# A change to a kernel

A Trainium2 kernel in raw Bass. Each change is traced through the code before it is run; then its result is given, and at the end why.

## The inputs

From the reference program:

~~~python
kernel_name = 'mk_decoder_preln_d2_seqx_r8_81ce50'
~~~

The reference program's inputs, by name, type and shape:

~~~text
x: float32 [8, 256, 128]
ctx_1024: float32 [8, 1601, 128]
L0_attn_gamma: float32 [128]
L0_attn_beta: float32 [128]
L0_attn_W_in: float32 [128, 256]
L0_attn_conv_w: float32 [3, 1, 128]
L0_attn_conv_b: float32 [128]
L0_attn_W_xp: float32 [128, 64]
L0_attn_W_Bg: float32 [128, 16]
L0_attn_W_Cg: float32 [128, 16]
L0_attn_W_dt: float32 [64, 128]
L0_attn_b_dt: float32 [128]
L0_attn_W_Bp: float32 [16, 128]
L0_attn_W_Cp: float32 [16, 128]
L0_attn_A: float32 [128]
L0_attn_D_skip: float32 [128]
L0_attn_W_out: float32 [128, 128]
L0_xattn_w_q: float32 [128, 128]
L0_xattn_b_q: float32 [128]
L0_xattn_w_k: float32 [128, 128]
L0_xattn_b_k: float32 [128]
L0_xattn_w_v: float32 [128, 128]
L0_xattn_b_v: float32 [128]
L0_xattn_w_0: float32 [128, 128]
L0_xattn_b_0: float32 [128]
L0_ffn_wqkv: float32 [2, 128, 1536]
L0_ffn_q_scale: float32 [2, 64]
L0_ffn_k_scale: float32 [2, 64]
L0_ffn_wo: float32 [2, 512, 128]
L0_ffn_ln_g: float32 [2, 128]
L0_ffn_ln_b: float32 [2, 128]
L0_ffn_w1: float32 [2, 128, 682]
L0_ffn_b1: float32 [2, 682]
L0_ffn_w2: float32 [2, 341, 128]
L0_ffn_b2: float32 [2, 128]
L1_attn_Wq: float32 [128, 128]
L1_attn_bq: float32 [128]
L1_attn_Wk: float32 [128, 128]
L1_attn_bk: float32 [128]
L1_attn_Wv: float32 [128, 128]
L1_attn_bv: float32 [128]
L1_xattn_Wq: float32 [128, 16, 64]
L1_xattn_bq: float32 [16, 64]
L1_xattn_Wk: float32 [128, 16, 64]
L1_xattn_bk: float32 [16, 64]
L1_xattn_Wv: float32 [128, 16, 64]
L1_xattn_bv: float32 [16, 64]
L1_xattn_Wo: float32 [16, 64, 128]
L1_xattn_bo: float32 [128]
L1_ffn_weights: float32 [128, 128]
L1_ffn_scale: float32 [128]
L1_ffn_bias: float32 [128]
~~~

## The kernel

This version passes the check below. Parts that the changes do not touch are left out, as marked.

~~~python
from contextlib import ExitStack
import concourse.bass as bass
from concourse import mybir
F32 = mybir.dt.float32
BF16 = mybir.dt.bfloat16
I32 = mybir.dt.int32
ALU = mybir.AluOpType
ACT = mybir.ActivationFunctionType
AX = mybir.AxisListType
P = 128
BANK = 512
EPS = 1e-5
def wait(eng, sem, value):
    if not isinstance(value, int) or value > 0:
        eng.wait_ge(sem, value)
class Order:
    def __init__(self, eng, sem):
        self.eng, self.sem, self.n = eng, sem, 0
    def done(self, ins):
        self.n += 1
        ins.then_inc(self.sem, 1)
        self.eng.wait_ge(self.sem, self.n)
class Stage:
    def __init__(self, nc, ctx, sems, name):
        self.nc, self.ctx, self.sems, self.name = nc, ctx, sems, name
    def sb(self, name, shape, dt=F32):
        return self.ctx.enter_context(self.nc.sbuf_tensor(f"{self.name}_{name}", shape, dt))
    def sem(self, name):
        return self.sems.new(f"{self.name}_{name}")
class Semaphores:
    def __init__(self, nc, ctx):
        self.nc, self.ctx, self.held = nc, ctx, []
# ... lines 33 to 38 left out
            def _(sp):
                for sem in self.held:
                    sp.sem_clear(sem)
def column(ap):
    return ap.rearrange("(p o) -> p o", o=1)
# ... lines 44 to 55 left out
def norm_scalar(act, st, var_ready, std_ready, count):
    act.wait_ge(var_ready, count)
    act.activation(st[:, 1, :], st[:, 1, :], ACT.Sqrt).then_inc(std_ready, 1)
# ... lines 59 to 62 left out
        zeroed, made = s.sem("zeroed"), s.sem("made")
        block = ctx.enter_context(nc.Block())
        @block.sync
        def _(sp):
            sp.dma_start(g.x[:, :, :], d["x"].rearrange("b (t p) c -> p (b t) c", p=P)).then_inc(x_loaded, 16)
            sp.wait_ge(x_loaded, 16)
# ... lines 69 to 88 left out
def scan_stage(nc, g, d):
    tokens = g.x.shape[1] * P
    T = tokens // P
# ... lines 92 to 95 left out
        hn = s.sb("hn", [P, T, P])
        sq = s.sb("sq", [P, T, P])
        st = s.sb("st", [P, 3, T])
        hT = s.sb("hT", [P, tokens])
# ... lines 100 to 102 left out
        low = s.sb("low", [112, tokens])
# ... lines 104 to 116 left out
        loaded, gap_zeroed = s.sem("loaded"), s.sem("gap_zeroed")
        var_ready, std_ready = s.sem("var_ready"), s.sem("std_ready")
        hn_ready, hn_transposed, hT_ready = s.sem("hn_ready"), s.sem("hn_transposed"), s.sem("hT_ready")
# ... lines 120 to 122 left out
        v_product, bm_product, cm_product = s.sem("v_product"), s.sem("bm_product"), s.sem("cm_product")
        v_ready, e_ready, u_ready, log_ready = s.sem("v_ready"), s.sem("e_ready"), s.sem("u_ready"), s.sem("log_ready")
        delta_ready, dA_ready = s.sem("delta_ready"), s.sem("dA_ready")
        gated_ready, out_product = s.sem("gated_ready"), s.sem("out_product")
        dve_order, act_order = s.sem("dve_order"), s.sem("act_order")
        LOADS = 15
        ps = g.ps
        lo, hi = ps[:, 0:tokens], ps[:, tokens:2 * tokens]
        block = ctx.enter_context(nc.Block())
# ... lines 132 to 148 left out
        def _(pool):
            pool.memset(w_low[:, :], 0.0).then_inc(gap_zeroed, 1)
# ... lines 151 to 242 left out
HEADS = 16
BATCHES = 8
TILES = 16
KEYS = 1601
KT = (KEYS + P - 1) // P
TAIL = KEYS - (KT - 1) * P
SPLIT = ((0, 401), (401, 400), (801, 400), (1201, 400))
# ... lines 250 to 252 left out
    whole = (KT - 1) * P
# ... lines 254 to 262 left out
        block = ctx.enter_context(nc.Block())
# ... lines 264 to 266 left out
        def _(sp):
            for b in range(BATCHES):
                wait(sp, transposed[1], 2 * b - 2)
                load_context(sp, d, b, raw[b % 2], raw_loaded[b % 2])
# ... lines 271 to 289 left out
        def _(act):
            copies(act, 0, lambda o, i: act.activation(o, i, ACT.Copy))
        @block.vector
        def _(dve):
            copies(dve, 1, dve.tensor_copy)
def transpose_tokens(g, pe, src, base, done):
    for t in range(TILES):
        last = pe.transpose(g.ps[:, base + t * P:base + (t + 1) * P], src[:, t, :], g.ident[:, :])
    last.then_inc(done, 1)
def cross_stage(nc, g, d, name, q_name, k_name, v_name, o_name, scale, merged):
    def weight(n):
        low, up = f"{name}_w_{n}", f"{name}_W{n}"
        return d[low] if low in d else d[up]
    def bias(n):
        low, up = f"{name}_b_{n}", f"{name}_b{n}"
# ... lines 305 to 308 left out
    wq, wk, wv = (columns(weight(n)) for n in (q_name, k_name, v_name))
# ... lines 310 to 312 left out
        so = Stage(nc, ctx, g.sems, name)
# ... lines 314 to 316 left out
        hT = so.sb("hT", [P, TILES * P])
# ... lines 318 to 323 left out
            heads_out = so.sb("heads_out", [P, TILES, HEADS * dh])
# ... lines 325 to 330 left out
        rows = s.sb("rows", [P, TILES, P])
# ... lines 332 to 337 left out
        block = ctx.enter_context(nc.Block())
# ... lines 339 to 351 left out
        def _(pe):
            pe.wait_ge(gathered, 16)
            transpose_tokens(g, pe, rows, 0, rows_transposed)
            pe.wait_ge(rowsT_ready, 1)
            pe.wait_ge(w_loaded, 32)
            for t in range(TILES):
                last = pe.matmul(g.ps[:, (TILES + t) * P:(TILES + t + 1) * P], rowsT[:, t * P:(t + 1) * P], wo_sb[:, :],
                                 start=True, stop=True)
            last.then_inc(product_done, 1)
        @block.scalar
        def _(act):
            act.wait_ge(rows_transposed, 1)
            act.activation(rowsT[:, :], g.ps[:, 0:TILES * P], ACT.Copy).then_inc(rowsT_ready, 1)
        @block.vector
        def _(dve):
            dve.wait_ge(w_loaded, 32)
            dve.tensor_tensor(heads_out[:, :, :], heads_out[:, :, :],
                              bv_rows[:, :].unsqueeze(1).to_broadcast([P, TILES, P]), ALU.add).then_inc(biased, 1)
            dve.wait_ge(product_done, 1)
            dve.tensor_tensor(g.x[:, :, :], g.x[:, :, :],
                              g.ps[:, TILES * P:2 * TILES * P].rearrange("p (t c) -> p t c", c=P), ALU.add)
def fold_weights(nc, g, name, A, B, cb, hT, scale, merged, wq, wk, wv, wo, bq, bk, bv, bo):
    nb = wq.shape[1] // P
    per = HEADS // nb
    dh = P // per
    with ExitStack() as ctx:
        s = Stage(nc, ctx, g.sems, name + "_fold")
        hn = s.sb("hn", [P, TILES, P])
        sq = s.sb("sq", [P, TILES, P])
        st = s.sb("st", [P, 3, TILES])
# ... lines 382 to 394 left out
        loaded, rows_made = s.sem("loaded"), s.sem("rows_made")
        var_ready, std_ready = s.sem("var_ready"), s.sem("std_ready")
        hn_ready, hn_transposed, hT_ready = s.sem("hn_ready"), s.sem("hn_transposed"), s.sem("hT_ready")
# ... lines 398 to 401 left out
        dve_order, pool_order = s.sem("dve_order"), s.sem("pool_order")
        ps = g.ps
        LOADS = 3 + 1 + 3 * nb + 1
        SUMS = 2 * BANK
        CB = 3 * BANK
        block = ctx.enter_context(nc.Block())
        @block.sync
        def _(sp):
            for i, w in enumerate((wq, wk, wv)):
                sp.dma_start(raw[:, i, :], w).then_inc(loaded, 16)
            sp.dma_start(wo_sb[:, :, :], wo.rearrange("(j p) c -> p j c", p=P)).then_inc(loaded, 16)
            for i, b in enumerate((bq, bk, bv)):
                for j in range(nb):
                    sp.dma_start(bcol[:, i, j:j + 1], column(b[j * P:(j + 1) * P])).then_inc(loaded, 16)
            sp.dma_start(bo_rows[:, :], bo.partition_broadcast(P)).then_inc(loaded, 16)
        @block.gpsimd
        def _(pool):
            order = Order(pool, pool_order)
            order.done(pool.memset(head_rows[:, :], 1.0))
            order.done(pool.memset(ones[:, :], 1.0))
            order.done(pool.affine_select(out=head_rows[:, :], in_=head_rows[:, :], compare_op=ALU.is_ge, fill=0.0,
                                          base=0, pattern=[[-dh, per]], channel_multiplier=1))
            pool.affine_select(out=head_rows[:, :], in_=head_rows[:, :], compare_op=ALU.is_ge, fill=0.0,
                               base=dh - 1, pattern=[[dh, per]], channel_multiplier=-1).then_inc(rows_made, 1)
# ... lines 426 to 511 left out
def cross_heads(nc, g, d, name, A, B, cb, hT, dest, width):
    with ExitStack() as ctx:
        s = Stage(nc, ctx, g.sems, name + "_heads")
# ... lines 515 to 519 left out
        mixed = s.sb("mixed", [P, 2 * P])
        peak = s.sb("peak", [P, 2, 3])
        shift = s.sb("shift", [P, 2])
        total = s.sb("total", [P, 2, 2, 2])
        inverse = s.sb("inverse", [P, 2, 2])
        kv_loaded = [s.sem(f"kv_loaded{i}") for i in range(2)]
        a_copied, q_product, q_ready = s.sem("a_copied"), s.sem("q_product"), s.sem("q_ready")
        scores_ready, parts_ready, peak_ready = s.sem("scores_ready"), s.sem("parts_ready"), s.sem("peak_ready")
        shift_ready, exp_done = s.sem("shift_ready"), s.sem("exp_done")
# ... lines 529 to 532 left out
        sums_ready, inverse_ready = s.sem("sums_ready"), s.sem("inverse_ready")
        ps = g.ps
        score = ps[:, 0:4 * BANK].rearrange("p (k n) -> p k n", n=BANK)
        tbank = [ps[:, (4 + i) * BANK:(5 + i) * BANK] for i in range(2)]
        mix = ps[:, 6 * BANK:6 * BANK + 2 * P]
# ... lines 538 to 542 left out
        block = ctx.enter_context(nc.Block())
# ... lines 544 to 556 left out
        def _(sp):
            for b in range(BATCHES):
                wait(sp, mix_product, HEADS * (b - 1))
                load_context(sp, d, b, kv[b % 2], kv_loaded[b % 2])
        @block.gpsimd
        def _(pool):
            with pool.Fori(0, BATCHES) as b:
                with pool.Fori(0, HEADS) as h:
                    pool.wait_ge(q_ready, b * HEADS + h)
                    pool.tensor_copy(a_head[:, :], A[:, :, :].rearrange("p h c -> p (h c)")[
                        :, bass.ds(h * (P + 1), P + 1)]).then_inc(a_copied, 1)
# ... lines 568 to 640 left out
        def copy_groups(eng, side, copy, n, k, q):
# ... lines 642 to 644 left out
            for j in (side, side + 2):
                t0, w = GROUPS[j]
                rows = P if j < 3 else TAIL
# ... lines 648 to 651 left out
        def _(act):
# ... lines 653 to 667 left out
            def step(b, h, k, slot, before):
                n = b * HEADS + h
                act.wait_ge(q_product, n + 1)
                act.activation(qT[k][:, :], q_ps, ACT.Identity, bias=a_head[:, P:P + 1]).then_inc(q_ready, 1)
# ... lines 672 to 682 left out
        def _(dve):
            def shifts(b, h, n, q):
# ... lines 685 to 688 left out
                dve.tensor_reduce(peak[:, q, 1:2], score[:, 1:4, 0:400], AX.XY, ALU.max).then_inc(parts_ready, 1)
                cb_u = cbf[:, bass.ds((b * 2 + q) * HEADS + h, 1)]
                dve.wait_ge(parts_ready, u + 1)
                dve.scalar_tensor_tensor(out=peak[:, q, 2:3], in0=peak[:, q, 0:1], scalar=peak[:, q, 1:2], in1=cb_u,
                                         op0=ALU.max, op1=ALU.add).then_inc(peak_ready, 1)
                dve.wait_ge(peak_ready, u + 1)
                dve.tensor_tensor(shift[:, q:q + 1], cb_u, peak[:, q, 2:3], ALU.subtract).then_inc(shift_ready, 1)
            def inverses(n, k):
                dve.wait_ge(exp_done, n * 4 + 4)
                dve.tensor_tensor(inverse[:, k, :], total[:, k, :, 0], total[:, k, :, 1], ALU.add).then_inc(sums_ready, 1)
                dve.wait_ge(sums_ready, n + 1)
                dve.reciprocal(inverse[:, k, :], inverse[:, k, :]).then_inc(inverse_ready, 1)
            def add_output(n, k, b, h):
                dve.wait_ge(out_product, n + 1)
                dve.wait_ge(inverse_ready, n + 1)
                for q in range(2):
                    if width == P:
                        rows = xf[:, bass.ds((b * 2 + q) * P, P)]
                        ins = dve.scalar_tensor_tensor(out=rows, in0=out_ps[:, q * P:(q + 1) * P],
                                                       scalar=inverse[:, k, q:q + 1], in1=rows, op0=ALU.mult,
                                                       op1=ALU.add)
                    else:
                        ins = dve.tensor_scalar(xf[:, bass.ds((b * 2 + q) * P + h * width, width)],
                                                out_ps[:, q * P:q * P + width], inverse[:, k, q:q + 1], None, ALU.mult)
                ins.then_inc(out_added, 1)
            def step(b, h, k, slot, before):
                n = b * HEADS + h
                if before >= 1:
                    copy_groups(dve, 1, dve.tensor_copy, n - 1, 1 - k, 1)
                shifts(b, h, n, 0)
                if before >= 1:
                    inverses(n - 1, 1 - k)
                if before >= 2:
                    if isinstance(h, int):
                        add_output(n - 2, k, b - 1, (h - 2) % HEADS)
                    else:
                        add_output(n - 2, k, b, h - 2)
                copy_groups(dve, 1, dve.tensor_copy, n, k, 0)
                shifts(b, h, n, 1)
            walk(dve, step)
            copy_groups(dve, 1, dve.tensor_copy, LAST, 1, 1)
# ... lines 730 to 735 stand in the diff
    c = i * BANK
    pe.matmul(g.ps[:, c:c + SPAN], g.identb[:, :], mask[:, :], start=True, stop=False, skip_group_check=True)
    pe.matmul(g.ps[:, c:c + P], q_tile(0), k_tiles(1), start=False, stop=False, skip_group_check=True)
    return pe.matmul(g.ps[:, c + P:c + SPAN], q_tile(1), k_tiles(2), start=False, stop=True, skip_group_check=True)
def slot_peaks(dve, g, half, peaks):
    banks = g.ps[:, half * 4 * BANK:(half + 1) * 4 * BANK].rearrange("p (i n) -> p i n", n=BANK)
    s = slice(4 * half, 4 * half + 4)
    dve.tensor_reduce(peaks[:, 0, s], banks[:, :, 0:P], AX.X, ALU.max, negate=True)
    return dve.tensor_reduce(peaks[:, 1, s], banks[:, :, P:SPAN], AX.X, ALU.max, negate=True)
def slot_exps(act, g, i, probs, peaks, sums, scale):
    c = i * BANK
    act.activation(probs[:, i, 0:P], g.ps[:, c:c + P], ACT.Exp, bias=peaks[:, 0, i:i + 1], scale=scale(0),
                   accum_out=sums[:, 0, i:i + 1])
    return act.activation(probs[:, i, P:SPAN], g.ps[:, c + P:c + SPAN], ACT.Exp, bias=peaks[:, 1, i:i + 1],
                          scale=scale(1), accum_out=sums[:, 1, i:i + 1])
def slot_normalize(dve, half, probs, inverse):
    s = slice(4 * half, 4 * half + 4)
    dve.tensor_tensor(probs[:, s, 0:P], probs[:, s, 0:P], inverse[:, 0, s].unsqueeze(2).to_broadcast([P, 4, P]),
                      ALU.mult)
    return dve.tensor_tensor(probs[:, s, P:SPAN], probs[:, s, P:SPAN],
                             inverse[:, 1, s].unsqueeze(2).to_broadcast([P, 4, 2 * P]), ALU.mult)
def slot_transposes(pe, g, i, probs):
    c = (6 + i % 2) * BANK
    for j in range(3):
        ins = pe.transpose(g.ps[:, c + j * P:c + (j + 1) * P], probs[:, i, j * P:(j + 1) * P], g.ident[:, :])
# ... lines 761 to 765 left out
LHEADS = 8
LDIM = 64
INNER = LHEADS * LDIM
SEQ = 2 * P
TOKENS = BATCHES * SEQ
def local_stage(nc, g, d):
    with ExitStack() as ctx:
        s = Stage(nc, ctx, g.sems, "local")
# ... lines 774 to 779 left out
def norm_to_channels(nc, g, name, dst):
    with ExitStack() as ctx:
        s = Stage(nc, ctx, g.sems, name)
        hn = s.sb("hn", [P, TILES, P])
        sq = s.sb("sq", [P, TILES, P])
        st = s.sb("st", [P, 3, TILES])
        var_ready, std_ready = s.sem("var_ready"), s.sem("std_ready")
        hn_ready, transposed, order_sem = s.sem("hn_ready"), s.sem("transposed"), s.sem("dve_order")
        block = ctx.enter_context(nc.Block())
        @block.vector
        def _(dve):
            order = Order(dve, order_sem)
            norm_vector(dve, order, g.x[:, :, :], hn[:, :, :], sq[:, :, :], st, var_ready, std_ready, 1)
            dve.sem_inc(hn_ready, 1)
        @block.scalar
        def _(act):
            norm_scalar(act, st, var_ready, std_ready, 1)
            act.wait_ge(transposed, 1)
            act.activation(dst[:, :], g.ps[:, 0:TOKENS], ACT.Copy)
        @block.tensor
        def _(pe):
            pe.wait_ge(hn_ready, 1)
            transpose_tokens(g, pe, hn, 0, transposed)
def channels_to_x(nc, g, name, src):
    with ExitStack() as ctx:
        s = Stage(nc, ctx, g.sems, name)
        transposed = s.sem("transposed")
        block = ctx.enter_context(nc.Block())
        @block.tensor
        def _(pe):
            for t in range(TILES):
                last = pe.transpose(g.ps[:, t * P:(t + 1) * P], src[:, t * P:(t + 1) * P], g.ident[:, :])
            last.then_inc(transposed, 1)
        @block.vector
        def _(dve):
            dve.wait_ge(transposed, 1)
            dve.tensor_tensor(g.x[:, :, :], g.x[:, :, :], g.ps[:, 0:TOKENS].rearrange("p (t c) -> p t c", c=P), ALU.add)
def local_attention(nc, g, d, yT, layer):
    with ExitStack() as ctx:
# ... lines 819 to 822 left out
        turned = s.sb("turned", [P, 4, 2, LDIM])
# ... lines 824 to 831 left out
        part = s.sb("part", [P, 4, LHEADS, LDIM])
        turn = s.sb("turn", [P, 4, LHEADS, LDIM])
        qT = s.sb("qT", [P, 4, SEQ])
        kT = s.sb("kT", [P, 4, SEQ])
        peaks = s.sb("peaks", [P, 2, SLOTS])
        shifts = s.sb("shifts", [P, 2, SLOTS])
        sums = s.sb("sums", [P, 2, SLOTS])
        inverse = s.sb("inverse", [P, 2, SLOTS])
        probs = s.sb("probs", [P, SLOTS, SPAN])
        probsT = s.sb("probsT", [P, SLOTS, SPAN])
# ... lines 842 to 849 left out
        ps = g.ps
        block = ctx.enter_context(nc.Block())
        LOADS = 3 + 4
        @block.sync
        def _(sp):
            sp.dma_start(wqkv[:, :], d["L0_ffn_wqkv"][layer]).then_inc(m["loaded"], 16)
            sp.dma_start(wo[:, :, :], d["L0_ffn_wo"][layer].rearrange("(j p) c -> p j c", p=P)).then_inc(m["loaded"], 16)
            for i in range(4):
                sp.dma_start(rotary[:, i, :, :], d["rotary"][i].rearrange("(t p) e -> p t e", p=P)).then_inc(m["loaded"], 16)
            sp.dma_start(scales[:, 0, :], d["L0_ffn_q_scale"][layer].partition_broadcast(P)).then_inc(m["loaded"], 16)
            sp.dma_start(scales[:, 1, :], d["L0_ffn_k_scale"][layer].partition_broadcast(P)).then_inc(m["loaded"], 16)
        def walk(eng, front, attend):
            front(0)
            with eng.Fori(0, BATCHES - 1) as b:
                attend(b, True)
            attend(BATCHES - 1, False)
# ... lines 866 to 922 left out
                dve.tensor_scalar(norm[:, :, :], norm[:, :, :], 1e-12, None, ALU.max).then_inc(m["dve_order"], 1)
# ... lines 924 to 926 left out
                dve.tensor_scalar(q_gain[:, :, :], rnorm[:, 0:2, :], 8.0, None, ALU.mult).then_inc(m["dve_order"], 1)
# ... lines 928 to 1101 left out
        sq = s.sb("sq", [P, TOKENS])
# ... lines 1103 to 1107 left out
        ps = g.ps
        lo, hi = ps[:, 0:TOKENS], ps[:, TOKENS:2 * TOKENS]
        loads = 1 + len(chunks) * 3 + 3
        block = ctx.enter_context(nc.Block())
# ... lines 1112 to 1122 left out
        def _(pool):
            order = Order(pool, m["pool_order"])
            order.done(pool.memset(mean_of[:, :], 1.0 / P))
            pool.sem_inc(m["constants"], 1)
            h3, y3 = (a.rearrange("p (b l) -> p b l", l=SEQ) for a in (h[:, :], yT[:, :]))
            order.done(pool.memset(h3[64:P, :, 0:1], 0.0))
            pool.tensor_copy(h3[64:P, :, 1:SEQ], y3[64:P, :, 0:SEQ - 1]).then_inc(m["shifted_ready"], 1)
# ... lines 1130 to 1136 left out
            dve.tensor_scalar(sq[:, :], hi, EPS, None, ALU.add).then_inc(m["var_ready"], 1)
# ... lines 1138 to 1192 left out
        so = Stage(nc, outer, g.sems, "causal")
        hT = so.sb("hT", [P, TOKENS])
        norm_to_channels(nc, g, "causal_norm", hT)
        causal_attention(nc, g, d, hT)
def causal_attention(nc, g, d, hT):
    with ExitStack() as ctx:
# ... lines 1199 to 1205 left out
        peaks = s.sb("peaks", [P, 2, SLOTS])
        sums = s.sb("sums", [P, 2, SLOTS])
        inverse = s.sb("inverse", [P, 2, SLOTS])
        probs = s.sb("probs", [P, SLOTS, SPAN])
        probsT = s.sb("probsT", [P, SLOTS, SPAN])
# ... lines 1211 to 1216 left out
        ps = g.ps
        lo, hi = ps[:, 0:TOKENS], ps[:, TOKENS:2 * TOKENS]
        block = ctx.enter_context(nc.Block())
        @block.sync
        def _(sp):
            for i, n in enumerate("qkv"):
                sp.dma_start(raw[:, i, :], d["L1_attn_W" + n]).then_inc(m["loaded"], 16)
                sp.dma_start(bcol[:, i:i + 1], column(d["L1_attn_b" + n])).then_inc(m["loaded"], 16)
# ... lines 1225 to 1264 left out
        def _(act):
# ... lines 1266 to 1272 left out
            for b in range(BATCHES):
                if b % 4 == 0:
                    act.wait_ge(m["peaks_ready"], b // 4 + 1)
                ins = slot_exps(act, g, b, probs, peaks, sums, lambda t: 1.0)
# ... lines 1277 to 1303 left out
def binary_stage(nc, g, d):
    with ExitStack() as outer:
        so = Stage(nc, outer, g.sems, "binary")
        hT = so.sb("hT", [P, TOKENS])
        norm_to_channels(nc, g, "binary_norm", hT)
        binary_product(nc, g, d, hT)
def binary_product(nc, g, d, hT):
    with ExitStack() as ctx:
        s = Stage(nc, ctx, g.sems, "binary_product")
        w = s.sb("w", [P, P])
        wT = s.sb("wT", [P, P])
        scale = s.sb("scale", [P, P])
        bias = s.sb("bias", [P, P])
        y = s.sb("y", [P, TILES, P])
        loaded, signs, w_transposed, w_ready = s.sem("loaded"), s.sem("signs"), s.sem("w_transposed"), s.sem("w_ready")
        product_done, dve_order = s.sem("product_done"), s.sem("dve_order")
        block = ctx.enter_context(nc.Block())
        wide = [P, TILES, P]
        @block.sync
        def _(sp):
            sp.dma_start(w[:, :], d["L1_ffn_weights"]).then_inc(loaded, 16)
            sp.dma_start(scale[:, :], d["L1_ffn_scale"].partition_broadcast(P)).then_inc(loaded, 16)
            sp.dma_start(bias[:, :], d["L1_ffn_bias"].partition_broadcast(P)).then_inc(loaded, 16)
        @block.vector
        def _(dve):
# ... lines 1329 to 1331 left out
            dve.tensor_scalar(w[:, :], w[:, :], 1.0, None, ALU.subtract).then_inc(signs, 1)
# ... lines 1333 to 1339 left out
        def _(act):
            act.wait_ge(w_transposed, 1)
            act.activation(wT[:, :], g.ps[:, 0:P], ACT.Copy).then_inc(w_ready, 1)
        @block.tensor
        def _(pe):
            pe.wait_ge(signs, 1)
            pe.transpose(g.ps[:, 0:P], w[:, :], g.ident[:, :]).then_inc(w_transposed, 1)
            pe.wait_ge(w_ready, 1)
            for t in range(TILES):
                last = pe.matmul(g.ps[:, t * P:(t + 1) * P], hT[:, t * P:(t + 1) * P], wT[:, :], start=True, stop=True)
            last.then_inc(product_done, 1)
class Globals:
    pass
def build(nc, d, out, stop=99):
    g = Globals()
    with ExitStack() as ctx:
        g.x = ctx.enter_context(nc.sbuf_tensor("x_residual", [P, 16, P], F32))
        g.ident = ctx.enter_context(nc.sbuf_tensor("ident", [P, P], F32))
        g.identb = ctx.enter_context(nc.sbuf_tensor("identb", [P, P], BF16))
        g.causal = ctx.enter_context(nc.sbuf_tensor("causal_mask", [P, 3 * P], BF16))
        g.band = ctx.enter_context(nc.sbuf_tensor("band_mask", [P, 3 * P], BF16))
# ... lines 1361 to 1367 stand in the diff
        for i, f in enumerate(stages):
            if i <= stop:
                with ExitStack() as sem_ctx:
                    g.sems = Semaphores(nc, sem_ctx)
                    f(nc, g, d)
                    g.sems.clear()
        stored = ctx.enter_context(nc.semaphore("stored"))
        block = ctx.enter_context(nc.Block())
        @block.sync
        def _(sp):
            sp.dma_start(out.rearrange("b (t p) c -> p (b t) c", p=P), g.x[:, :, :]).then_inc(stored, 16)
            sp.wait_ge(stored, 16)
def rotary_tables():
    import numpy as np
    f = np.float32
    half = np.arange(0, LDIM, 2, dtype=f)
    inv_freq = (f(1.0) / np.power(f(10000.0), half / f(LDIM))).astype(f)
    t = np.arange(SEQ, dtype=f)
    freqs = np.tile(t[:, None] * inv_freq[None, :], (1, 2)).astype(f)
    base = ((half + f(0.4 * LDIM)) / f(1.4 * LDIM)).astype(f)
    power = ((t - SEQ // 2) / f(WINDOW // 2)).astype(f)
    scale = np.tile(np.power(base[None, :], power[:, None]), (1, 2)).astype(f)
# ... lines 1390 to 1406 left out
~~~

## The check

Each version is built for the chip and then run in the instruction-level simulator with its race detector on. The run must end, and the outputs must be finite and agree with the reference within bounds. A version can fail by a data race, a semaphore race, a deadlock, NaN or inf, wrong values, a read of memory that it has not written, or a refusal by the build. The simulator fills memory that was never written with NaN and refuses most reads of bytes that still belong to an earlier tile. The race detector takes semaphore waits and drains, with what follows from them, as order. Queue order serves between TensorE's matmuls and transposes, except in the row-tile case below; on another engine it does not order a compute instruction's write after an earlier compute instruction's read, whatever the distance. It also counts as data races, when nothing orders them, two engines on one PSUM bank and 32-partition quadrant, reads included; two matmuls from different row tiles of one tiling mode into one bank and quadrant; and two Pool instructions in which different Q7 cores both read or both write the same 16 partitions, the cores being counted from each operand's start partition. A wait on an engine's compute instruction covers its earlier compute instructions. Most reads of SBUF or PSUM bytes last written under another tensor's name are refused, padding included.

## Change 1, to the kernel above

~~~diff
--- before.py
+++ after.py
@@ -730,6 +730,445 @@
             inverses(LAST, 1)
             add_output(LAST - 1, 0, BATCHES - 1, HEADS - 2)
             add_output(LAST, 1, BATCHES - 1, HEADS - 1)
+PRODUCTS = 6
+SHIFT_ROWS = 3
+PAIR = 2 * 2 * P
+QUADS = HEADS // 4
+WINDOW_KEYS = KEYS // 4 + 1
+CHUNKS = 16
+LAG = 2
+SCORE_RING = 2
+PROBS_RING = 4
+def narrow_cross_stage(nc, g, d, name, scale):
+    dh = P // HEADS
+    qd = nc.dram_tensor(name + "_queries", (3, P, TILES * P), BF16, kind="Internal").ap()
+    kd = nc.dram_tensor(name + "_keys", (3, BATCHES, P, KEYS), BF16, kind="Internal").ap()
+    vd = nc.dram_tensor(name + "_values", (BATCHES, P, KT * HEADS * (dh + 1)), F32, kind="Internal").ap()
+    narrow_queries(nc, g, d, name, qd, scale)
+    narrow_keys(nc, g, d, name, kd, vd, dh)
+    with ExitStack() as ctx:
+        so = Stage(nc, ctx, g.sems, name)
+        heads_out = so.sb("heads_out", [P, TILES, P])
+        narrow_heads(nc, g, name, qd, kd, vd, heads_out, dh)
+        reshuffled_output(nc, g, name, heads_out, d[name + "_w_0"], d[name + "_b_v"], dh)
+def narrow_queries(nc, g, d, name, qd, scale):
+    with ExitStack() as ctx:
+        s = Stage(nc, ctx, g.sems, name + "_q")
+        hn = s.sb("hn", [P, TILES, P])
+        sq = s.sb("sq", [P, TILES, P])
+        st = s.sb("st", [P, 3, TILES])
+        hT = s.sb("hT", [P, TILES * P])
+        q = s.sb("q", [P, TILES * P])
+        rest = s.sb("rest", [P, TILES * P])
+        parts = s.sb("parts", [P, 3, TILES * P], BF16)
+        wq = s.sb("wq", [P, P])
+        bq = s.sb("bq", [P, 1])
+        b0_rows = s.sb("b0_rows", [P, P])
+        loaded, var_ready, std_ready = s.sem("loaded"), s.sem("var_ready"), s.sem("std_ready")
+        hn_ready, hn_transposed, hT_ready = s.sem("hn_ready"), s.sem("hn_transposed"), s.sem("hT_ready")
+        q_product, parts_ready, stored = s.sem("q_product"), s.sem("parts_ready"), s.sem("stored")
+        dve_order = s.sem("dve_order")
+        block = ctx.enter_context(nc.Block())
+        @block.sync
+        def _(sp):
+            sp.dma_start(wq[:, :], d[name + "_w_q"]).then_inc(loaded, 16)
+            sp.dma_start(bq[:, :], column(d[name + "_b_q"])).then_inc(loaded, 16)
+            sp.dma_start(b0_rows[:, :], d[name + "_b_0"].partition_broadcast(P)).then_inc(loaded, 16)
+            for i in range(3):
+                sp.wait_ge(parts_ready, i + 1)
+                sp.dma_start(qd[i], parts[:, i, :]).then_inc(stored, 16)
+            sp.wait_ge(stored, 3 * 16)
+        @block.vector
+        def _(dve):
+            order = Order(dve, dve_order)
+            norm_vector(dve, order, g.x[:, :, :], hn[:, :, :], sq[:, :, :], st, var_ready, std_ready, 1)
+            dve.sem_inc(hn_ready, 1)
+            dve.wait_ge(loaded, 3 * 16)
+            order.done(dve.tensor_tensor(g.x[:, :, :], g.x[:, :, :],
+                                         b0_rows[:, :].unsqueeze(1).to_broadcast([P, TILES, P]), ALU.add))
+            dve.wait_ge(q_product, 1)
+            order.done(dve.tensor_scalar(q[:, :], g.ps[:, 0:4 * BANK], bq[:, 0:1], scale, ALU.add, ALU.mult))
+            order.done(dve.tensor_copy(parts[:, 0, :], q[:, :]))
+            dve.sem_inc(parts_ready, 1)
+            order.done(dve.tensor_tensor(rest[:, :], q[:, :], parts[:, 0, :], ALU.subtract))
+            order.done(dve.tensor_copy(parts[:, 1, :], rest[:, :]))
+            dve.sem_inc(parts_ready, 1)
+            dve.tensor_tensor(parts[:, 2, :], rest[:, :], parts[:, 1, :], ALU.subtract).then_inc(parts_ready, 1)
+        @block.scalar
+        def _(act):
+            norm_scalar(act, st, var_ready, std_ready, 1)
+            act.wait_ge(hn_transposed, 1)
+            act.activation(hT[:, :], g.ps[:, 4 * BANK:8 * BANK], ACT.Copy).then_inc(hT_ready, 1)
+        @block.tensor
+        def _(pe):
+            pe.wait_ge(hn_ready, 1)
+            transpose_tokens(g, pe, hn, 4 * BANK, hn_transposed)
+            pe.wait_ge(hT_ready, 1)
+            pe.wait_ge(loaded, 3 * 16)
+            for i in range(4):
+                last = pe.matmul(g.ps[:, i * BANK:(i + 1) * BANK], wq[:, :], hT[:, i * BANK:(i + 1) * BANK],
+                                 start=True, stop=True)
+            last.then_inc(q_product, 1)
+def narrow_keys(nc, g, d, name, kd, vd, dh):
+    with ExitStack() as ctx:
+        s = Stage(nc, ctx, g.sems, name + "_kv")
+        wk = s.sb("wk", [P, P])
+        wv = s.sb("wv", [P, P])
+        bk = s.sb("bk", [P, 1])
+        keys = [s.sb(f"keys{i}", [P, KEYS]) for i in range(2)]
+        rest = [s.sb(f"rest{i}", [P, KEYS]) for i in range(2)]
+        parts = [s.sb(f"parts{i}", [P, 3, KEYS], BF16) for i in range(2)]
+        values = [s.sb(f"values{i}", [P, KT, HEADS, dh + 1]) for i in range(2)]
+        loaded, ones_made = s.sem("loaded"), s.sem("ones_made")
+        k_product, k_ready, high_ready = s.sem("k_product"), s.sem("k_ready"), s.sem("high_ready")
+        rest_ready, middle_ready, parts_ready = s.sem("rest_ready"), s.sem("middle_ready"), s.sem("parts_ready")
+        v_product, v_ready = s.sem("v_product"), s.sem("v_ready")
+        k_stored = [s.sem(f"k_stored{i}") for i in range(2)]
+        v_stored = [s.sem(f"v_stored{i}") for i in range(2)]
+        ps = g.ps
+        V = 4 * BANK
+        whole = KT - 1
+        block = ctx.enter_context(nc.Block())
+        @block.sync
+        def _(sp):
+            sp.dma_start(wk[:, :], d[name + "_w_k"]).then_inc(loaded, 16)
+            sp.dma_start(wv[:, :], d[name + "_w_v"]).then_inc(loaded, 16)
+            sp.dma_start(bk[:, :], column(d[name + "_b_k"])).then_inc(loaded, 16)
+            for b in range(BATCHES):
+                k = b % 2
+                sp.wait_ge(v_ready, b + 1)
+                sp.dma_start(vd[b], values[k][:, :, :, :].rearrange("p t h e -> p (t h e)")).then_inc(v_stored[k], 16)
+                sp.wait_ge(parts_ready, b + 1)
+                sp.dma_start(kd[:, b].rearrange("i p n -> p i n"), parts[k][:, :, :]).then_inc(k_stored[k], 16)
+            for k in range(2):
+                sp.wait_ge(v_stored[k], 16 * BATCHES // 2)
+                sp.wait_ge(k_stored[k], 16 * BATCHES // 2)
+        @block.gpsimd
+        def _(pool):
+            for k in range(2):
+                pool.memset(values[k][:, :, :, :], 1.0).then_inc(ones_made, 1)
+            for b in range(BATCHES):
+                k = b % 2
+                pool.wait_ge(high_ready, b + 1)
+                wait(pool, parts_ready, b - 1)
+                pool.tensor_tensor(rest[k][:, :], keys[k][:, :], parts[k][:, 0, :], ALU.subtract)\
+                    .then_inc(rest_ready, 1)
+        @block.vector
+        def _(dve):
+            for b in range(BATCHES):
+                k = b % 2
+                dve.wait_ge(k_ready, b + 1)
+                wait(dve, k_stored[k], 16 * (b // 2))
+                dve.tensor_copy(parts[k][:, 0, :], keys[k][:, :]).then_inc(high_ready, 1)
+                dve.wait_ge(rest_ready, b + 1)
+                dve.tensor_copy(parts[k][:, 1, :], rest[k][:, :]).then_inc(middle_ready, 1)
+                dve.wait_ge(middle_ready, b + 1)
+                dve.tensor_tensor(parts[k][:, 2, :], rest[k][:, :], parts[k][:, 1, :], ALU.subtract)\
+                    .then_inc(parts_ready, 1)
+        @block.scalar
+        def _(act):
+            act.wait_ge(loaded, 3 * 16)
+            act.wait_ge(ones_made, 2)
+            for b in range(BATCHES):
+                k = b % 2
+                act.wait_ge(k_product, b + 1)
+                wait(act, rest_ready, b - 1)
+                act.activation(keys[k][:, 0:401], ps[:, 0:401], ACT.Identity, bias=bk[:, 0:1])
+                act.activation(keys[k][:, 401:KEYS].rearrange("p (a n) -> p a n", n=400),
+                               ps[:, BANK:4 * BANK].rearrange("p (a n) -> p a n", n=BANK)[:, :, 0:400], ACT.Identity,
+                               bias=bk[:, 0:1]).then_inc(k_ready, 1)
+                act.wait_ge(v_product, b + 1)
+                wait(act, v_stored[k], 16 * (b // 2))
+                act.activation(values[k][:, 0:whole, :, 0:dh],
+                               ps[:, V:V + whole * P].rearrange("p (t h e) -> p t h e", h=HEADS, e=dh), ACT.Copy)
+                act.activation(values[k][0:TAIL, whole, :, 0:dh],
+                               ps[0:TAIL, V + whole * P:V + KT * P].rearrange("p (h e) -> p h e", e=dh), ACT.Copy)\
+                    .then_inc(v_ready, 1)
+        @block.tensor
+        def _(pe):
+            pe.wait_ge(loaded, 3 * 16)
+            for b in range(BATCHES):
+                wait(pe, k_ready, b)
+                for i, (c, w) in enumerate(SPLIT):
+                    last = pe.matmul(ps[:, i * BANK:i * BANK + w], wk[:, :], g.ctxT[:, b, c:c + w], start=True, stop=True)
+                last.then_inc(k_product, 1)
+                wait(pe, v_ready, b)
+                for t in range(KT):
+                    rows = P if t < whole else TAIL
+                    last = pe.matmul(ps[0:rows, V + t * P:V + (t + 1) * P], g.ctxT[:, b, t * P:t * P + rows], wv[:, :],
+                                     start=True, stop=True)
+                last.then_inc(v_product, 1)
+def narrow_heads(nc, g, name, qd, kd, vd, heads_out, dh):
+    with ExitStack() as ctx:
+        s = Stage(nc, ctx, g.sems, name + "_heads")
+        kstack = [s.sb(f"kstack{j}", [P, 2, KEYS], BF16) for j in range(QUADS)]
+        qstack = [s.sb(f"qstack{j}", [P, 2, PAIR], BF16) for j in range(QUADS)]
+        values = [s.sb(f"values{j}", [P, KT, 4, dh + 1]) for j in range(QUADS)]
+        probsT = [s.sb(f"probsT{i}", [P, 2, PAIR]) for i in range(PROBS_RING)]
+        peaks = [s.sb(f"peaks{i}", [P, 4, 2]) for i in range(2)]
+        peak = s.sb("peak", [P, 4])
+        rest = s.sb("rest", [P, 4])
+        lows = [s.sb(f"lows{i}", [P, 2, P], BF16) for i in range(2)]
+        mixed = s.sb("mixed", [P, 2 * P])
+        zeros = s.sb("zeros", [P, 2, PAIR], BF16)
+        inverse = s.sb("inverse", [P, 2, 4])
+        cleared = s.sem("cleared")
+        loaded = [s.sem(f"loaded{j}") for j in range(QUADS)]
+        chunk_ready, chunk_taken = s.sem("chunk_ready"), s.sem("chunk_taken")
+        lows_ready, rows_product = s.sem("lows_ready"), s.sem("rows_product")
+        upper_copied, lower_copied = s.sem("upper_copied"), s.sem("lower_copied")
+        score_ready, exp_done, tile_mixed = s.sem("score_ready"), s.sem("exp_done"), s.sem("tile_mixed")
+        mix_copied, mix_turned, mix_divided = s.sem("mix_copied"), s.sem("mix_turned"), s.sem("mix_divided")
+        max_step, inverse_ready = s.sem("max_step"), s.sem("inverse_ready")
+        bank_cleared = s.sem("bank_cleared")
+        ps = g.ps
+        half = [ps[:, 2 * i * BANK:(2 * i + 2) * BANK].rearrange("p (a n) -> p a n", n=BANK) for i in range(2)]
+        score = [ps[:, (4 + i) * BANK:(5 + i) * BANK] for i in range(SCORE_RING)]
+        mix = ps[:, 7 * BANK:7 * BANK + 2 * P]
+        side = ps[:, 6 * BANK:6 * BANK + 2 * P]
+        LOADS = 2 + 2 * 2 * 3 * 2 + 1
+        QN = BATCHES * QUADS
+        STEPS = 2 * KT
+        out_f = heads_out[:, :, :].rearrange("p t c -> p (t c)")
+        kf = kd.rearrange("i b r n -> i (b r) n")
+        vf = vd.rearrange("b p (t h e) -> (b p) t (h e)", t=KT, h=HEADS)
+        block = ctx.enter_context(nc.Block())
+        def walk(eng, stream):
+            for j in range(QUADS):
+                stream(0, j)
+            with eng.Fori(1, BATCHES - 1) as b:
+                for j in range(QUADS):
+                    stream(b, j)
+            for j in range(QUADS):
+                stream(BATCHES - 1, j)
+        def is_last(b, j, ahead):
+            return isinstance(b, int) and b * QUADS + j + ahead >= QN
+        @block.gpsimd
+        def _(pool):
+            for j in range(QUADS):
+                pool.memset(kstack[j][:, :, :], 0.0).then_inc(cleared, 1)
+                pool.memset(qstack[j][:, :, :], 0.0).then_inc(cleared, 1)
+            for i in range(2):
+                pool.memset(lows[i][:, :, :], 0.0).then_inc(cleared, 1)
+            pool.memset(zeros[:, :, :], 0.0).then_inc(cleared, 1)
+            count = 2 * QUADS + 3
+            pool.wait_ge(cleared, count)
+            for i in range(2):
+                for j in range(QUADS):
+                    pool.memset(kstack[j][64 * i:64 * i + SHIFT_ROWS, :, :], 1.0).then_inc(cleared, 1)
+                count += QUADS
+                pool.wait_ge(cleared, count)
+        @block.sync
+        def _(sp):
+            sp.wait_ge(cleared, 4 * QUADS + 3)
+            def stream(b, j):
+                n = b * QUADS + j
+                if not (isinstance(b, int) and b == 0):
+                    sp.wait_ge(tile_mixed, (n - QUADS + 1) * KT)
+                for i in range(2):
+                    sp.dma_start(qstack[j][64 * i:64 * i + SHIFT_ROWS, :, :], zeros[64 * i:64 * i + SHIFT_ROWS, :, :])\
+                        .then_inc(loaded[j], 16)
+                for r in range(2):
+                    for i in range(2):
+                        h = 4 * j + 2 * r + i
+                        row = 64 * i + SHIFT_ROWS
+                        for part, copies in ((0, 3), (1, 2), (2, 1)):
+                            rows = copies * dh
+                            sp.dma_start(kstack[j][row:row + rows, r, :],
+                                         kf[part:part + 1, bass.ds(b * P + h * dh, dh), :].to_broadcast([copies, dh, KEYS]))\
+                                .then_inc(loaded[j], 16)
+                            sp.dma_start(qstack[j][row:row + rows, r, i * 2 * P:(i + 1) * 2 * P],
+                                         qd[0:copies, h * dh:(h + 1) * dh, bass.ds(b * (2 * P), 2 * P)])\
+                                .then_inc(loaded[j], 16)
+                            row += rows
+                sp.dma_start(values[j][:, :, :, :].rearrange("p t h e -> p t (h e)"),
+                             vf[bass.ds(b * P, P), :, 4 * j * (dh + 1):4 * (j + 1) * (dh + 1)]).then_inc(loaded[j], 16)
+            walk(sp, stream)
+        @block.tensor
+        def _(pe):
+            def chunk(m, j, r, c):
+                i, q, side_half = c // 4, c // 2 % 2, c % 2
+                wait(pe, chunk_taken, m * 8 + c - 1)
+                for a in range(2):
+                    k0 = (2 * side_half + a) * (WINDOW_KEYS - 1)
+                    ins = pe.matmul(half[c % 2][:, a, 0:WINDOW_KEYS], qstack[j][:, r, (2 * i + q) * P:(2 * i + q + 1) * P],
+                                    kstack[j][:, r, k0:k0 + WINDOW_KEYS], start=True, stop=True)
+                ins.then_inc(chunk_ready, 1)
+            def first_loads(b, j):
+                pe.wait_ge(loaded[j], (b + 1) * (16 * LOADS))
+            def mix_tile(n, j, t):
+                if t == 0:
+                    wait(pe, mix_copied, n)
+                pe.wait_ge(exp_done, n * STEPS + 2 * t + 2)
+                rows_ = P if t < KT - 1 else TAIL
+                for h in range(4):
+                    ins = pe.matmul(mix[32 * h:32 * h + dh + 1, :], values[j][0:rows_, t, h, :],
+                                    probsT[(j * KT + t) % PROBS_RING][0:rows_, h // 2, (h % 2) * 2 * P:(h % 2 + 1) * 2 * P],
+                                    start=(t == 0), stop=(t == KT - 1), tile_position=(0, 32 * h))
+                ins.then_inc(tile_mixed, 1)
+            def turn(n):
+                pe.wait_ge(mix_copied, n + 1)
+                wait(pe, mix_divided, n)
+                for q in range(2):
+                    ins = pe.transpose(side[:, q * P:(q + 1) * P], mixed[:, q * P:(q + 1) * P], g.ident[:, :])
+                ins.then_inc(mix_turned, 1)
+            def stream(b, j):
+                n = b * QUADS + j
+                taken = 0
+                for t in range(KT):
+                    for r in range(2):
+                        i = 2 * t + r
+                        if t == 0:
+                            pe.wait_ge(upper_copied, n * 2 + r + 1)
+                            pe.wait_ge(lower_copied, n * 2 + r + 1)
+                        wait(pe, exp_done, n * STEPS + i - SCORE_RING + 1)
+                        rows_ = P if t < KT - 1 else TAIL
+                        pe.matmul(score[i % SCORE_RING][0:rows_, :], kstack[j][:, r, t * P:t * P + rows_], qstack[j][:, r, :],
+                                  start=True, stop=True).then_inc(score_ready, 1)
+                        if r == 0:
+                            for _ in range(2 if t in (2, 6, 10) else 1):
+                                if taken < 8 and not is_last(b, j, 1):
+                                    chunk(2 * n + 3, (j + 1) % QUADS, 1, taken)
+                                if taken >= 8 and not is_last(b, j, 2):
+                                    if taken == 8:
+                                        first_loads(b + (j + 2) // QUADS, (j + 2) % QUADS)
+                                    chunk(2 * n + 4, (j + 2) % QUADS, 0, taken - 8)
+                                taken += 1
+                    if t >= LAG:
+                        mix_tile(n, j, t - LAG)
+                    elif not (isinstance(b, int) and n == 0):
+                        mix_tile(n - 1, (j - 1) % QUADS, KT - LAG + t)
+                    if t == 2 and not (isinstance(b, int) and n == 0):
+                        turn(n - 1)
+                    if t == 4 and not is_last(b, j, 1):
+                        wait(pe, mix_divided, n)
+                        rows_at(2 * n + 2, 0)
+                    if t == 9 and not is_last(b, j, 1):
+                        pe.wait_ge(upper_copied, 2 * n + 3)
+                        pe.wait_ge(lower_copied, 2 * n + 3)
+                        rows_at(2 * n + 3, 1)
+            def rows_at(m, parity):
+                pe.wait_ge(lows_ready, m + 1)
+                for q in range(2):
+                    ins = pe.matmul(side[:, q * P:(q + 1) * P], lows[parity][:, q, :], g.identb[:, :], start=True, stop=True)
+                ins.then_inc(rows_product, 1)
+            pe.wait_ge(bank_cleared, 1)
+            first_loads(0, 0)
+            for c in range(8):
+                chunk(0, 0, 0, c)
+            for c in range(8):
+                chunk(1, 0, 1, c)
+            rows_at(0, 0)
+            first_loads(0, 1)
+            for c in range(8):
+                chunk(2, 1, 0, c)
+            pe.wait_ge(upper_copied, 1)
+            pe.wait_ge(lower_copied, 1)
+            rows_at(1, 1)
+            walk(pe, stream)
+            for t in range(KT - LAG, KT):
+                mix_tile(QN - 1, QUADS - 1, t)
+            turn(QN - 1)
+        @block.scalar
+        def _(act):
+            def copy_lower(m, j, r):
+                act.wait_ge(rows_product, m + 1)
+                act.activation(qstack[j][64:64 + SHIFT_ROWS, r, 2 * P:4 * P], side[64:64 + SHIFT_ROWS, :], ACT.Copy)\
+                    .then_inc(lower_copied, 1)
+            def copy_mix(n):
+                act.wait_ge(tile_mixed, (n + 1) * KT)
+                wait(act, mix_turned, n)
+                act.activation(mixed[:, :], mix, ACT.Copy).then_inc(mix_copied, 1)
+            def stream(b, j):
+                n = b * QUADS + j
+                for t in range(KT):
+                    for r in range(2):
+                        i = 2 * t + r
+                        rows_ = P if t < KT - 1 else TAIL
+                        act.wait_ge(score_ready, n * STEPS + i + 1)
+                        if r == 0:
+                            wait(act, tile_mixed, n * KT + t - PROBS_RING + 1)
+                        act.activation(probsT[(j * KT + t) % PROBS_RING][0:rows_, r, :], score[i % SCORE_RING][0:rows_, :], ACT.Exp)\
+                            .then_inc(exp_done, 1)
+                    if t == 1 and not (isinstance(b, int) and n == 0):
+                        copy_mix(n - 1)
+                    if t == 5 and not is_last(b, j, 1):
+                        copy_lower(2 * n + 2, (j + 1) % QUADS, 0)
+                    if t == 10 and not is_last(b, j, 1):
+                        copy_lower(2 * n + 3, (j + 1) % QUADS, 1)
+            copy_lower(0, 0, 0)
+            copy_lower(1, 0, 1)
+            walk(act, stream)
+            copy_mix(QN - 1)
+        @block.vector
+        def _(dve):
+            dve.memset(mix, 0.0).then_inc(bank_cleared, 1)
+            def chunk(m, parity, c):
+                i, q = c // 4, c // 2 % 2
+                dve.wait_ge(chunk_ready, m * 8 + c + 1)
+                dve.tensor_reduce(peaks[parity][:, 2 * q + i, c % 2:c % 2 + 1], half[c % 2][:, :, 0:WINDOW_KEYS], AX.XY,
+                                  ALU.max).then_inc(chunk_taken, 1)
+            def maxima(m, parity):
+                dve.wait_ge(chunk_taken, m * 8 + 8)
+                wait(dve, rows_product, m - 1)
+                low = lows[parity]
+                pk = peak[:, :].rearrange("p (q i) -> p q i", i=2)
+                rs = rest[:, :].rearrange("p (q i) -> p q i", i=2)
+                def part(i):
+                    return low[:, :, i:P:64]
+                dve.tensor_tensor(peak[:, :], peaks[parity][:, :, 0], peaks[parity][:, :, 1], ALU.max).then_inc(max_step, 1)
+                dve.wait_ge(max_step, m * 4 + 1)
+                dve.tensor_scalar(part(0), pk, -1.0, None, ALU.mult).then_inc(max_step, 1)
+                dve.wait_ge(max_step, m * 4 + 2)
+                dve.scalar_tensor_tensor(out=rs, in0=pk, scalar=-1.0, in1=part(0), op0=ALU.mult, op1=ALU.subtract)\
+                    .then_inc(max_step, 1)
+                dve.wait_ge(max_step, m * 4 + 3)
+                dve.tensor_copy(part(1), rs).then_inc(max_step, 1)
+                dve.wait_ge(max_step, m * 4 + 4)
+                dve.tensor_tensor(part(2), rs, part(1), ALU.subtract).then_inc(lows_ready, 1)
+            def copy_upper(m, j, r):
+                dve.wait_ge(rows_product, m + 1)
+                dve.tensor_copy(qstack[j][0:SHIFT_ROWS, r, 0:2 * P], side[0:SHIFT_ROWS, :]).then_inc(upper_copied, 1)
+            def divide(n, b, j):
+                dve.wait_ge(mix_turned, n + 1)
+                turned = side.rearrange("p (q h e) -> p q h e", q=2, h=4)
+                dve.reciprocal(inverse[:, :, :], turned[:, :, :, dh]).then_inc(inverse_ready, 1)
+                dve.wait_ge(inverse_ready, n + 1)
+                for q in range(2):
+                    ins = dve.tensor_tensor(
+                        out_f[:, bass.ds((b * 2 + q) * P + 4 * j * dh, 4 * dh)].rearrange("p (h e) -> p h e", e=dh),
+                        turned[:, q, :, 0:dh], inverse[:, q, :].unsqueeze(2).to_broadcast([P, 4, dh]), ALU.mult)
+                ins.then_inc(mix_divided, 1)
+            def stream(b, j):
+                n = b * QUADS + j
+                for c in range(CHUNKS):
+                    if c < 8 and not is_last(b, j, 1):
+                        chunk(2 * n + 3, 1, c)
+                    if c >= 8 and not is_last(b, j, 2):
+                        chunk(2 * n + 4, 0, c - 8)
+                    if c == 4 and not (isinstance(b, int) and n == 0):
+                        divide(n - 1, b if j else b - 1, (j - 1) % QUADS)
+                    if c == 6 and not is_last(b, j, 1):
+                        copy_upper(2 * n + 2, (j + 1) % QUADS, 0)
+                    if c == 7 and not is_last(b, j, 1):
+                        maxima(2 * n + 3, 1)
+                    if c == 12 and not is_last(b, j, 1):
+                        copy_upper(2 * n + 3, (j + 1) % QUADS, 1)
+                    if c == 15 and not is_last(b, j, 2):
+                        maxima(2 * n + 4, 0)
+            for c in range(8):
+                chunk(0, 0, c)
+            maxima(0, 0)
+            for c in range(8):
+                chunk(1, 1, c)
+            copy_upper(0, 0, 0)
+            maxima(1, 1)
+            for c in range(8):
+                chunk(2, 0, c)
+            copy_upper(1, 0, 1)
+            maxima(2, 0)
+            walk(dve, stream)
+            divide(QN - 1, BATCHES - 1, QUADS - 1)
 SLOTS = 8
 SPAN = 3 * P
 def slot_scores(pe, g, mask, i, q_tile, k_tiles):
@@ -1361,7 +1800,7 @@
         g.ps = ctx.enter_context(nc.psum_tensor("banks", [P, 8 * BANK], F32))
         g.ctxT = ctx.enter_context(nc.sbuf_tensor("contextT", [P, BATCHES, KEYS], F32))
         stages = [load_stage, context_stage, scan_stage,
-                  lambda *a: cross_stage(*a, "L0_xattn", "q", "k", "v", "0", 8 ** -0.5, False),
+                  lambda *a: narrow_cross_stage(*a, "L0_xattn", 8 ** -0.5),
                   local_stage, causal_stage,
                   lambda *a: cross_stage(*a, "L1_xattn", "q", "k", "v", "o", 64 ** -0.5, True),
                   binary_stage]
~~~

### Trace

1. Hunks in order.
   - Constants; `narrow_cross_stage` with DRAM tensors `qd`, `kd`, `vd`.
   - `narrow_queries`: banks 0-3 for q, 4-7 for transposes; semaphores `q_product`, `parts_ready`, `stored`.
   - `narrow_keys`: banks 0-3 keys, 4-7 values; double-buffered `keys`, `rest`, `parts`, `values`.
   - `narrow_heads`: banks 0-3 `half`, 4-5 `score`, 6 `side`, 7 `mix`; stacks per quad j, `probsT` ring of 4.
   - `build`: the L0 cross stage becomes `narrow_cross_stage`.

2. Shapes. dh = 8, KT = 13, TAIL = 65. Stack rows are 3 + 24 + 16 + 8 = 51, under 64. The key windows start at 0, 400, 800, 1200 with 401 keys, so the last ends at 1601. The key copies (3, 2, 1) meet query parts (0,1,2), (0,1), (0): six products. Globals take about 60 KiB per partition. `narrow_heads` adds 25,616 + 8,192 + 7,488 + 16,384 bytes plus small tiles, and heads_out 8 KiB. Space closes.

3. `narrow_queries`. Is `g.x` changed while the norm reads it? The Order waits precede `hn_ready`, and the add comes after. `parts_ready` increments come after an `order.done` wait, or sit on the last subtract; SP waits i + 1 for part i. SP ends on `stored` 48, so `qd` is landed. The bias `b0_rows` is under `loaded` 48. Closed.

4. `narrow_keys`, b = 0, 2, 7. `keys[0]` at b = 2: ACT waits `rest_ready` 1, which Pool gives after `high_ready` 1, so both readers are done. `rest[0]` at b = 2: Pool waits `parts_ready` 1. `parts[0]`: DVE waits `k_stored[0]` 16; at b = 7, 48 on `k_stored[1]` covers b = 1, 3, 5. `values` uses the same counts. PE waits `k_ready` b and `v_ready` b before rewriting the banks. V + 13·128 = 1664 columns is inside banks 4-7. Unwritten tail rows of `values` hold the memset 1.0, and `act.wait_ge(ones_made, 2)` orders that. Final waits of 64 on each of four semaphores match four DMAs each.

5. Pool memsets in `narrow_heads`. First group: 8 + 2 + 1 = 11 = `2 * QUADS + 3`, waited. The ones at partitions 0 and then 64 are separated by waits at 15 and 19. A memset starting at 64 is counted from a different core than the full one, but the wait stands between. SP waits 19, the total.

6. Loads. Per stream: 2 zero DMAs, 2·2·3·2 = 24, 1 values = 27; `LOADS = 2 + 2 * 2 * 3 * 2 + 1` = 27. The wait is the full total, and the next load on `loaded[j]` starts only after `tile_mixed >= (n - 3) * KT`, so no partial count can satisfy it. The Trainium skill's DMA page says only the full count means landed; this is the full one. Stream 29 waits for n = 31; n = 0 and 1 are in the prologue. A [24, 1601] destination faces a [3, 8, 1601] source: equal element counts and order.

7. Chunks. Per PE stream: 13 + 3 extras (t = 2, 6, 10) = 16 = CHUNKS. Before chunk c, `chunk_taken >= m*8 + c - 1` frees the half used by c - 2. m = 0: waits -1, 0, 1. At c = 0 of m = 2n+4 the wait is for chunk 6 of the former m. DVE reads the other pair of banks meanwhile. n = 30 runs m = 63 only; n = 31 none.

8. `maxima` hazards. Step 5 reads `rest` and increments `lows_ready`, not waited directly by DVE. Does the next `rs` write race with it? Between maxima(2n+3) and maxima(2n+4) stands `copy_upper(2n+3)`, waiting on `rows_product` 2n+4, which PE issues after `lows_ready` 2n+4. Between maxima(2n+4) and maxima(2n+5) stands `copy_upper(2n+4)` at c = 6. The prologue alternates too. `lows[parity]` rewrite waits `rows_product` m - 1, covering rows_at(m-2). `peaks[parity]` is read by step 1, which is waited by `max_step`. Closed.

9. Bank 6. rows_at(2n+2) at t = 4 waits `mix_divided` n; rows_at(2n+3) at t = 9 waits both copies at 2n+3; `turn(n)` in stream n+1 at t = 2 comes after the t = 0, r = 1 waits for 2n+4. copy_upper reads quadrant 0 on DVE and copy_lower quadrant 2 on ACT; the Trainium skill's PSUM page says different quadrants of one bank do not collide. `divide` reads all quadrants, but ACT's reads are ordered before `turn`.

10. Bank 7. Only rows 32h to 32h+8 are matmul outputs. Does copying all 128 partitions read unwritten rows? `dve.memset(mix, 0.0)` wrote them under the same tensor, and PE waits `bank_cleared`. Each head starts its group in its own quadrant; the PSUM page puts the zero region at bank × written quadrants, so the four starts do not clear each other. All use row tile 0. Tile 0 of n waits `mix_copied` n; `mixed` rewrite waits `mix_turned` n.

11. `probsT` slot (j·13 + t) % 4: a batch advances 52, a multiple of 4, so slots continue over streams. ACT waits `tile_mixed >= n*13 + t - 3`, the tile four back. Scores at i wait `exp_done` n·26 + i - 1, with two banks. PE at lag 2 needs exp t - 2 only, so no cycle.

12. Cross-engine cycles, middle stream. DVE after chunk 4 waits `mix_turned` n; PE turns at t = 2, having issued chunks 0-3, and needs ACT's copy at t = 1, which needs PE's tile 12 at t = 1. PE t = 4 needs the divide, which needs only chunk 4 from t = 3. copy_upper at c = 6 needs t = 4; maxima at c = 7 feeds t = 9; copy_upper at c = 12 needs t = 9, chunk 12 coming at t = 10. Prologue: rows_at(1) follows chunks of m = 2, and DVE asks for `rows_product` 2 only after them. No cycle.

13. Values. Shift parts sum to -peak in rows 0-2 and 64-66 against key rows of 1.0; `peaks` index 2q + i matches the (q i) view. Off-head query columns stay 0. Head 4j + 2r + i meets `mix` head h by h // 2 and h % 2. Turned column 8 holds the sum, and output columns 4j·8 + 8h match. `inverse` rewrite is behind `mix_turned`, itself behind `mix_divided`.

14. The body of `reshuffled_output` is partly left out, so its signature is not checked. The riskiest new access is the reuse of bank 6 by three engines, closed by the `upper_copied`, `lower_copied` and `mix_divided` waits on PE. Remaining risk lies in the builder's view of the reshaped DMA sources and the 128×32 tile position. The forecast is a pass.

Verdict before the run: it passes the check (chance of passing: 80 in 100).

### Result

The version passed the check.

## Why change 1 passed

A near version failed with a data race:

~~~text
PsumBankConflict: PSUM bank conflict (core 0): PE WRITE(banks) and the earlier DVE READ(banks) both use PSUM bank 6, partitions 0-31, and nothing orders them: the earlier instruction is DVE instruction #1085 and engine PE is only synchronized with DVE instructions through #1082.
Prior Instruction I-6779 : DVE TensorTensor out=[dt.float32@L0_xattn_heads_out_set+1984:[[2048, 128], [1, 32]]] in=[dt.float32@banks_set+3200:[[4096, 128], [32, 4], [1, 8]], dt.float32@L0_xattn_heads_inverse_set+4:[[8, 128], [1, 4], [0, 8]]] op=AluOpType.mult  update:S[L0_xattn_heads_mix_divided]++1
[cut]
~~~

From that version to this one (the hunks that bear on the fault; 8 others are left out):

~~~diff
--- before.py
+++ after.py
@@ -1020,4 +1009,5 @@
             def turn(n):
                 pe.wait_ge(mix_copied, n + 1)
+                wait(pe, mix_divided, n)
                 for q in range(2):
                     ins = pe.transpose(side[:, q * P:(q + 1) * P], mixed[:, q * P:(q + 1) * P], g.ident[:, :])
~~~

Bank 6 is the tightest place: PE transposes and `rows_at` write `side`, while DVE's `divide` and both shift-row copies read it.

In streams 0 to 30, the `t == 4` branch runs `wait(pe, mix_divided, n)`, covering `divide(n - 1)` before `rows_at(2n + 2)`. In stream 31, `not is_last(b, j, 1)` is false because 31 + 1 >= 32, so that wait disappears. The next bank 6 write is `turn(QN - 1)`, after the walk.

The near version's `turn` waited only on `mix_copied`. Its message names a DVE read at `banks_set+3200` = 6·512 + 128, with output offset 1984 = (7·2 + 1)·128 + 64. That is `divide(30)`, b = 7, j = 2, q = 1. The cut message does not name the PE instruction; it is likely the transpose in `turn(31)`.

Here `turn` adds `wait(pe, mix_divided, n)`. With n = 31 it requires 31 increments, the last from `divide(30)`. In turns 1 to 30 the same count was already waited for at `t == 4` of stream n.

The deciding rule is the check's: two engines on one PSUM bank and quadrant need an order, reads included. The Trainium skill's PSUM page gives the same collision rule for trn2.

The trace in hindsight. The forecast was right. Steps 9, 13 and 14 bear on it. Step 14 cites the `mix_divided` waits on PE, and step 13 notes that `mix_turned` is behind `mix_divided`, but neither runs the last turn.

Step 9 is incomplete: what it says of "`turn(n)` in stream n+1 at t = 2" holds for turns 0 to 30 only. `turn(31)` follows the walk, there is no stream 32, and stream 31 skips the `t == 4` wait. Only the wait inside `turn` orders it after `divide(30)`.

Step 3 rested on the left-out body of `norm_vector`, and step 14 left `reshuffled_output` open. The pass settles, for this check, step 14's doubts about the reshaped DMA sources and the tile position.

To carry over. When a pipelined loop reuses a PSUM bank across engines, trace the epilogue with its guards: a wait inside a branch skipped on the last trip no longer protects a write placed after the loop.
